# A change to a kernel

A Trainium2 kernel in Tile for eight cores. Each change is traced through the code before it is run; then its result is given, and at the end why.

## The inputs

From the reference program:

~~~python
kernel_name = 'mk_seq_postln_d1_jaxref_r8_bfee4a'
_drawn_inputs = setup_float32
def setup_float32(seed: int=0):
    np.random.seed(seed)
    _w = jnp.asarray
    def _L0_attn_setup():
        import jax, jax.numpy as jnp
        import numpy as np
        B, L, D, H = (2, 256, 128, 16)
        C = D // H
        SCALE = 1.0 / np.sqrt(D).astype(np.float32)
        key = jax.random.key(0)
        ks = jax.random.split(key, 5)
        return {'x': jax.random.normal(ks[0], (B, L, D), dtype=jnp.float32), 'w_qkv': jax.random.normal(ks[1], (3 * D, D), dtype=jnp.float32) * (1.0 / np.sqrt(D)), 'b_qkv': jax.random.normal(ks[2], (3 * D,), dtype=jnp.float32) * 0.02, 'w_o': jax.random.normal(ks[3], (D, D), dtype=jnp.float32) * (1.0 / np.sqrt(D)), 'b_o': jax.random.normal(ks[4], (D,), dtype=jnp.float32) * 0.02}
    _L0_attn_in = _L0_attn_setup()
    def _L0_ffn_setup():
        import jax, jax.numpy as jnp
        import numpy as np
        NUM_EXPERTS = 8
        N_EMBD = 128
        D_FF = 4 * N_EMBD
        B, S = (4, 256)
        key = jax.random.key(0)
        ks = jax.random.split(key, 6)
        x = jax.random.normal(ks[0], (B, S, N_EMBD), dtype=jnp.float32)
        gate_w = jax.random.normal(ks[1], (N_EMBD, NUM_EXPERTS), dtype=jnp.float32) * 0.02
        w1 = jax.random.normal(ks[2], (NUM_EXPERTS, N_EMBD, D_FF), dtype=jnp.float32) * 0.02
        b1 = jnp.zeros((NUM_EXPERTS, D_FF), dtype=jnp.float32)
        w2 = jax.random.normal(ks[3], (NUM_EXPERTS, D_FF, N_EMBD), dtype=jnp.float32) * 0.02
        b2 = jnp.zeros((NUM_EXPERTS, N_EMBD), dtype=jnp.float32)
        return {'x': x, 'gate_w': gate_w, 'w1': w1, 'b1': b1, 'w2': w2, 'b2': b2}
    _L0_ffn_in = _L0_ffn_setup()
    _d = {'L0_attn_x': _L0_attn_in['x'], 'L0_attn_w_qkv': _L0_attn_in['w_qkv'], 'L0_attn_b_qkv': _L0_attn_in['b_qkv'], 'L0_attn_w_o': _L0_attn_in['w_o'], 'L0_attn_b_o': _L0_attn_in['b_o'], 'L0_ffn_gate_w': _L0_ffn_in['gate_w'], 'L0_ffn_w1': _L0_ffn_in['w1'], 'L0_ffn_b1': _L0_ffn_in['b1'], 'L0_ffn_w2': _L0_ffn_in['w2'], 'L0_ffn_b2': _L0_ffn_in['b2']}
    _x0 = _d['L0_attn_x']
    _d['L0_attn_x'] = jax.random.normal(jax.random.fold_in(jax.random.key(0), 1), (8, 512, 128), dtype=_x0.dtype)
    del _x0
    return _d
def setup_float32(seed=0):
    import zlib
    import numpy as np
    out = dict(_drawn_inputs(seed))
    spreads = {'L0_ffn_b1': (0.0, 0.8), 'L0_ffn_b2': (0.0, 0.477)}
    factors = {'L0_attn_b_qkv': 4.89,
     'L0_attn_b_o': 5.421,
     'L0_ffn_gate_w': 3.068,
     'L0_ffn_w1': 6.179,
     'L0_ffn_w2': 5.617}
    for name, (base, spread) in spreads.items():
        noise = np.random.default_rng([zlib.crc32(name.encode()), seed]).standard_normal(out[name].shape)
        drawn = base * np.exp(spread * noise) if base else spread * noise
        out[name] = jnp.asarray(drawn.astype(out[name].dtype))
    for name, factor in factors.items():
        out[name] = (out[name] * factor).astype(out[name].dtype)
    return out
def setup_inputs():
    return {k: jnp.asarray(v).astype(jnp.bfloat16) for k, v in setup_float32(0).items()}
~~~

## The kernel

This version passes the check below.

~~~python
import numpy as np
import concourse.bass as bass
import concourse.tile as tile
from concourse import mybir
from concourse.libnrt import get_dma_mask_from_physical, PhysicalAddress, ArmIdentity
BF = mybir.dt.bfloat16
F16 = mybir.dt.float16
F32 = mybir.dt.float32
I32 = mybir.dt.int32
U32 = mybir.dt.uint32
AF = mybir.ActivationFunctionType
OP = mybir.AluOpType
AX = mybir.AxisListType
ET = mybir.EngineType
SCALE = float(1.0 / np.sqrt(128.0))
EPS = 1e-5
CAP = 96
NS = 3
CAPB = 64
SAFE = 36.0
def input_shard_spec():
    return {"L0_attn_x": (("core_a", "core_b", "hbm"), None, None)}
def phys_of(arm, logical):
    for k in range(128):
        a = ArmIdentity(arm.node_id_4 * 128 + k, n=512 if arm.node_id_4 else 128)
        if a.logical == logical:
            return k
    raise AssertionError
def kernel(tc, ins, outs):
    nc = tc.nc
    out = outs[0]
    x = ins["L0_attn_x"]
    wqkv, bqkv = ins["L0_attn_w_qkv"], ins["L0_attn_b_qkv"]
    wo, bo = ins["L0_attn_w_o"], ins["L0_attn_b_o"]
    gw, w1, b1, w2, b2 = (ins["L0_ffn_" + k] for k in ("gate_w", "w1", "b1", "w2", "b2"))
    ar = np.arange(128)
    cf = np.zeros((128, 3 * 128 + 4 + 8 + 8 + 8 + 4), np.float32)
    cf[:, 0:128] = np.eye(128)
    cf[:, 128:256] = ar[:, None] < ar[None, :]
    cf[:, 256:384] = (ar[:, None] // 8) == (ar[None, :] // 8)
    for i in range(4):
        cf[:, 384 + i] = ((ar // 8) % 4 == i)
    for e in range(8):
        cf[:, 388 + e] = ar + CAP * e
        cf[0, 396 + e] = CAP * e
        cf[0, 404 + e] = CAPB * e
    for b in range(4):
        cf[:, 412 + b] = ar + 128 * b
    cf_d = nc.inline_tensor(cf, name="constf")
    from contextlib import ExitStack
    with ExitStack() as st:
        P1 = st.enter_context(tc.tile_pool(name="p1", bufs=1))
        PW = st.enter_context(tc.tile_pool(name="pw", bufs=3))
        PP = st.enter_context(tc.tile_pool(name="pp", bufs=8))
        psS = st.enter_context(tc.tile_pool(name="psS", bufs=2, space=bass.MemoryType.PSUM))
        psN = st.enter_context(tc.tile_pool(name="psN", bufs=2, space=bass.MemoryType.PSUM))
        psM = st.enter_context(tc.tile_pool(name="psM", bufs=2, space=bass.MemoryType.PSUM))
        nc.scalar.preload_act_table_set("natural_log_exp_and_others")
        def T(shape, dt, name):
            return P1.tile(shape, dt, name=name)
        x_sb = T([128, 4, 128], BF, "x_sb")
        nc.sync.dma_start(out=x_sb[:], in_=x[0].rearrange("(p t) d -> p t d", p=128))
        wq_sb = T([128, 3, 128], BF, "wq_sb")
        nc.scalar.dma_start(out=wq_sb[:], in_=wqkv[:, :].rearrange("(t p) d -> p t d", p=128))
        bq_sb = T([128, 3], BF, "bq_sb")
        nc.sync.dma_start(out=bq_sb[:], in_=bqkv[:].rearrange("(t p) -> p t", p=128))
        cst = T([128, 416], F32, "cst")
        nc.sync.dma_start(out=cst[:], in_=cf_d[:, :])
        wo_sb = T([128, 128], BF, "wo_sb")
        nc.sync.dma_start(out=wo_sb[:], in_=wo[:, :])
        gw_sb = T([128, 8], BF, "gw_sb")
        nc.sync.dma_start(out=gw_sb[:], in_=gw[:, :])
        w1_sb = T([128, 8, 512], BF, "w1_sb")
        w10 = T([128, 8, 512], BF, "w10")
        nc.sync.dma_start(out=w1_sb[:], in_=w1[:, :, :].rearrange("e p f -> p e f"))
        nc.sync.dma_start(out=w10[:], in_=w1[:, 0:1, :].rearrange("e o f -> o e f").broadcast_to([128, 8, 512]))
        bo_sb = T([128, 1], BF, "bo_sb")
        nc.sync.dma_start(out=bo_sb[:], in_=bo[:].rearrange("(e o) -> e o", o=1))
        w1p = T([128, 8, 512], BF, "w1p")
        w2_sb = T([128, 8, 4, 128], BF, "w2_sb")
        b2_sb = T([8, 128], BF, "b2_sb")
        b2r = T([1, 8, 128], BF, "b2r")
        iof = T([128, 128], F32, "iof")
        idb = T([128, 128], BF, "idb")
        z32 = T([128, 512], BF, "z32")
        onz = T([128, 4, 32], BF, "onz")
        vz = T([128, 4, 4, 128], BF, "vz")
        mhalf = T([128, 2], F32, "mhalf")
        ebase = T([128, 8], F32, "ebase")
        onesb = T([128, 128], BF, "onesb")
        ones16 = T([128, 128], F16, "ones16")
        onr = T([128, 128], BF, "onr")
        iota8 = T([128, 8], U32, "iota8")
        iosl = T([128, 8 * CAP], F16, "iosl")
        sid = T([128, 8, 128], F16, "sid")
        sidB = T([128, 4, 128], F16, "sidB")
        posB = T([128, 128], F16, "posB")
        land = T([128, 8, 4, 128], BF, "land")
        bqf = T([128, 3], F32, "bqf")
        def transp(dst, srcs, copy, pool=None, tag="m"):
            ps = (pool or psM).tile([128, 512], BF, name="ps_t", tag=tag)
            for n, s in enumerate(srcs):
                nc.tensor.transpose(ps[:, n * 128:(n + 1) * 128], s, idb[:])
            copy(dst, ps[:, 0:128 * len(srcs)])
        x1b = T([128, 5, 128], BF, "x1b")
        xT = T([128, 512], BF, "xT")
        wT = T([128, 384], BF, "wT")
        qT = T([128, 512], BF, "qT")
        kT = T([128, 512], BF, "kT")
        kTm = T([128, 4, 512], BF, "kTm")
        def proj(k):
            ps = psM.tile([128, 512], F32, name="ps_q", tag="m")
            nc.tensor.matmul(ps[:], lhsT=wT[:, k * 128:(k + 1) * 128], rhs=xT[:], start=True, stop=True)
            return ps
        with tc.manual_schedule(engines={ET.Activation, ET.PE, ET.DVE, ET.Pool}):
            nc.gpsimd.iota(iof[:], pattern=[[1, 128]], base=0, channel_multiplier=-1, allow_small_or_imprecise_dtypes=True)
            nc.vector.memset(z32[:], 0.0)
            nc.vector.tensor_scalar(idb[:], iof[:], 0.0, None, op0=OP.is_equal)
            warm = psS.tile([128, 2, 512], F32, name="S")
            for k in range(8):
                nc.tensor.matmul(warm[:, k % 2, :], lhsT=z32[:, 0:128], rhs=z32[:], start=True, stop=True)
            nc.gpsimd.memset(vz[:].rearrange("p a b c -> p (a b c)").bitcast(U32), 0)
            nc.gpsimd.tensor_copy(bqf[:], bq_sb[:])
            nc.vector.memset(onz[:], 0.0)
            for i in range(4):
                nc.vector.memset(onz[:, i, 8 * i:8 * i + 8], 1.0)
            nc.vector.memset(mhalf[:], -0.5)
            nc.vector.memset(ebase[:], float(np.e))
            nc.vector.memset(onesb[:], 1.0)
            nc.vector.memset(ones16[:], 1.0)
            nc.vector.memset(x1b[:, :, 0:1], 1.0)
            nc.vector.memset(onr[:], 0.0)
            nc.vector.memset(onr[0:1, :], 1.0)
            nc.vector.memset(onr[32:33, :], 1.0)
            transp(xT[:], [x_sb[:, t, :] for t in range(4)], nc.vector.tensor_copy, psN, "nd")
            transp(wT[:, 128:256], [wq_sb[:, 1, :]], nc.scalar.copy)
            transp(wT[:, 0:128], [wq_sb[:, 0, :]], nc.scalar.copy, psN, "nd")
            psk = proj(1)
            psq = proj(0)
            nc.vector.tensor_scalar(kTm[:, 0, :], psk[:], bqf[:, 1:2], cst[:, 384:385], op0=OP.add, op1=OP.mult)
            nc.scalar.activation(qT[:], psq[:], AF.Identity, bias=bqf[:, 0:1])
            nc.scalar.activation(kT[:], psk[:], AF.Identity, bias=bqf[:, 1:2])
            transp(wT[:, 256:384], [wq_sb[:, 2, :]], nc.vector.tensor_copy)
        nc.sync.dma_start(out=w2_sb[:], in_=w2[:, :, :].rearrange("e (c p) d -> p e c d", p=128))
        nc.sync.dma_start(out=b2_sb[:], in_=b2[:, :])
        nc.sync.dma_start(out=b2r[:], in_=b2[:, :].rearrange("(o e) d -> o e d", o=1))
        def keep_warm(nd, n, first=False):
            for k in range(n):
                nc.tensor.matmul(nd[:, 256:512], lhsT=z32[:, 0:128], rhs=z32[:, 0:256], start=first, stop=first,
                                 skip_group_check=True)
        def v_proj():
            psv = psM.tile([128, 512], F32, name="ps_v", tag="m")
            for mc in range(4):
                sl = slice(mc * 128, (mc + 1) * 128)
                nc.tensor.matmul(psv[:, sl], lhsT=xT[:, sl], rhs=wT[:, 256:384], start=True, stop=True)
            for i in range(4):
                src = psv[:].rearrange("p (m j c) -> p m j c", m=4, j=4)[:, :, :, 8 * i:8 * i + 8]
                dst = vz[:, i].rearrange("p m (j c) -> p m j c", j=4)[:, :, :, 8 * i:8 * i + 8]
                nc.vector.tensor_copy(dst, src)
                if i < 3:
                    nc.vector.tensor_scalar(kTm[:, i + 1, :], kT[:], cst[:, 385 + i:386 + i], None, op0=OP.mult)
        WG = T([128, 136], BF, "WG")
        WGl = T([128, 8], BF, "WGl")
        XG = T([128, 136], BF, "XG")
        brow = T([128, 136], BF, "brow")
        csn = T([128, 8], F32, "csn")
        trib = T([128, 128], BF, "trib")
        blkb = T([128, 128], BF, "blkb")
        id16 = T([128, 128], F16, "id16")
        baser = T([128, 2, 8], BF, "baser")
        flag = T([128, 1], I32, "flag")
        fb = T([128, 1], F32, "fb")
        sq = T([128, 2, 512], BF, "sq")
        mm = T([128, 2], F32, "mm")
        bd = T([128, 1], F32, "bd")
        def pool_w1(es):
            for e in es:
                nc.gpsimd.tensor_tensor(w1p[:, e, :], w1_sb[:, e, :], w10[:, e, :], op=OP.subtract)
        def pool_a():
            nc.gpsimd.memset(brow[:], 0.0)
            nc.gpsimd.tensor_scalar(XG[:, 0:128], cst[:, 0:128], 2.0, None, op0=OP.mult)
            nc.gpsimd.tensor_scalar(XG[:, 128:136], gw_sb[:], 2.0, None, op0=OP.mult)
            nc.gpsimd.iota(iota8[:], pattern=[[1, 8]], base=0, channel_multiplier=0, allow_small_or_imprecise_dtypes=True)
            nc.gpsimd.iota(iosl[:], pattern=[[1, 8 * CAP]], base=0, channel_multiplier=0, allow_small_or_imprecise_dtypes=True)
            nc.gpsimd.iota(sid[:], pattern=[[CAP, 8], [0, 128]], base=0, channel_multiplier=1, allow_small_or_imprecise_dtypes=True)
            nc.gpsimd.iota(sidB[:], pattern=[[128, 4], [0, 128]], base=0, channel_multiplier=1, allow_small_or_imprecise_dtypes=True)
            nc.gpsimd.tensor_copy(trib[:], cst[:, 128:256])
            nc.gpsimd.tensor_copy(baser[:].rearrange("p a b -> p (a b)"), cst[:, 396:412])
            nc.gpsimd.tensor_copy(id16[:], cst[:, 0:128])
            nc.gpsimd.tensor_copy(blkb[:], cst[:, 256:384])
            nc.gpsimd.tensor_tensor(sq[:, 0, :], qT[:], qT[:], op=OP.mult)
            nc.gpsimd.tensor_tensor(sq[:, 1, :], kT[:], kT[:], op=OP.mult)
            pool_w1(range(6))
        def pool_b():
            pool_w1(range(6, 8))
            nc.sync.dma_start(out=w1p[0:1], in_=b1[:, :].rearrange("(o e) f -> o e f", o=1))
        def pool_c():
            nc.gpsimd.memset(land[:].rearrange("p a b c -> p (a b c)").bitcast(U32), 0)
        def derived_a():
            transp(WG[:, 0:128], [wo_sb[:]], nc.vector.tensor_copy)
            psg = psM.tile([128, 16], F32, name="ps_wg", tag="m")
            nc.tensor.matmul(psg[:, 0:8], lhsT=wo_sb[:], rhs=gw_sb[:], start=True, stop=True)
            nc.tensor.matmul(psg[:, 8:16], lhsT=onesb[:], rhs=gw_sb[:], start=True, stop=True)
            nc.vector.tensor_copy(WG[:, 128:136], psg[:, 0:8])
            nc.vector.tensor_tensor(WGl[:], psg[:, 0:8], WG[:, 128:136], op=OP.subtract)
            nc.vector.tensor_scalar(csn[:], psg[:, 8:16], -1.0, None, op0=OP.mult)
        def derived_b():
            psb = psM.tile([1, 136], F32, name="ps_br", tag="m")
            kw = dict(skip_group_check=True)
            nc.tensor.matmul(psb[:, 0:128], lhsT=bo_sb[:], rhs=idb[:], start=True, stop=False, **kw)
            nc.tensor.matmul(psb[:, 128:136], lhsT=bo_sb[:], rhs=gw_sb[:], start=False, stop=False, **kw)
            nc.tensor.matmul(psb[:, 128:136], lhsT=bq_sb[:, 2:3], rhs=WGl[:], start=False, stop=False, **kw)
            nc.tensor.matmul(psb[:], lhsT=bq_sb[:, 2:3], rhs=WG[:], start=False, stop=True, **kw)
            nc.vector.tensor_copy(brow[0:1, :], psb[:])
            nc.vector.tensor_tensor(brow[32:33, :], psb[:], brow[0:1, :], op=OP.subtract)
        def guard(n):
            ps = psM.tile([128, 512], F32, name="ps_bd", tag="m")
            nc.tensor.matmul(ps[:], lhsT=blkb[:], rhs=sq[:, n, :], start=True, stop=True)
            nc.vector.tensor_reduce(mm[:, n:n + 1], ps[:], axis=AX.X, op=OP.max)
            if n == 1:
                nc.vector.tensor_tensor(bd[:], mm[:, 0:1], mm[:, 1:2], op=OP.mult)
        def guard_diag():
            db = T([128, 128], BF, "db")
            nc.vector.tensor_scalar(db[:], idb[:], bd[:], None, op0=OP.mult)
            return db
        def guard_flag(db):
            ps2 = psM.tile([128, 128], F32, name="ps_bd2", tag="m")
            nc.tensor.matmul(ps2[:], lhsT=onesb[:], rhs=db[:], start=True, stop=True)
            bm = T([128, 1], F32, "bm")
            nc.vector.tensor_reduce(bm[:], ps2[:], axis=AX.X, op=OP.max)
            nc.vector.tensor_scalar(fb[:], bm[:], (SAFE / SCALE) ** 2, None, op0=OP.is_gt)
        headsT = T([128, 512], BF, "headsT")
        x1 = T([128, 5, 128], F32, "x1")
        pw_ = T([128, 5], F32, "pw_")
        oh = T([128, 5, 8], BF, "oh")
        yo = T([128, 4, 128], BF, "yo")
        perm = T([128, NS, 8 * CAP], BF, "perm")
        posT = T([128, NS * 128], F16, "posT")
        permB = T([128, 512], BF, "permB")
        permTB = T([128, 4, 128], BF, "permTB")
        xsB = T([128, 512], BF, "xsB")
        ysB = T([128, 4, 128], BF, "ysB")
        def qk(u):
            c, i, jp = u // 8, (u // 2) % 4, u % 2
            S = psS.tile([128, 2, 512], F32, name="S")
            for mc in range(4):
                for hh in range(2):
                    r = slice(32 * (2 * jp + hh), 32 * (2 * jp + hh) + 32)
                    nc.tensor.matmul(S[:, hh, mc * 128:(mc + 1) * 128], lhsT=kTm[r, i, mc * 128:(mc + 1) * 128],
                                     rhs=qT[r, c * 128:(c + 1) * 128], start=True, stop=True,
                                     tile_position=(32 * (2 * jp + hh), 0))
            pt = PP.tile([128, 2, 512], BF, name="pt")
            nc.scalar.activation(pt[:], S[:], AF.Exp, scale=SCALE)
            return pt
        def av(nd, i, pts):
            kw = dict(skip_group_check=True)
            for mc in range(4):
                for dn in range(2):
                    for j in range(4):
                        r = slice(32 * j, 32 * j + 32)
                        nc.tensor.matmul(nd[r, dn * 128:(dn + 1) * 128],
                                         lhsT=onz[:, i, :] if dn else vz[:, i, mc, r],
                                         rhs=pts[j // 2][:, j % 2, mc * 128:(mc + 1) * 128],
                                         start=(i == 0 and mc == 0 and dn == 0), stop=(i == 3 and mc == 3),
                                         tile_position=(0, 32 * j), **kw)
        def norm_rc(nd):
            rc = PW.tile([128, 128], F32, name="rc")
            nc.vector.reciprocal(rc[:], nd[:, 128:256])
            return rc
        def norm_mul(t, nd, rc):
            nc.vector.tensor_tensor(headsT[:, t * 128:(t + 1) * 128], nd[:, 0:128], rc[:], op=OP.mult)
        def z_mm(t, xt=None, ht=None, pool=None, tag="m"):
            sl = slice(t * 128, (t + 1) * 128)
            xt = xT[:, sl] if xt is None else xt
            ht = headsT[:, sl] if ht is None else ht
            pz = (pool or psM).tile([128, 136], F32, name="ps_z", tag=tag)
            kw = dict(skip_group_check=True)
            nc.tensor.matmul(pz[:], lhsT=xt, rhs=XG[:], start=True, stop=False, **kw)
            nc.tensor.matmul(pz[:], lhsT=onr[:], rhs=brow[:], start=False, stop=False, **kw)
            nc.tensor.matmul(pz[:, 128:136], lhsT=ht, rhs=WGl[:], start=False, stop=False, **kw)
            nc.tensor.matmul(pz[:], lhsT=ht, rhs=WG[:], start=False, stop=True, **kw)
            return pz
        def ln_stats(src, mv=None, rs=None):
            bs = PW.tile([128, 6], F32, name="bs")
            nc.vector.bn_stats(bs[:], src)
            mv = PW.tile([128, 2], F32, name="mv") if mv is None else mv
            nc.vector.bn_aggr(mv[:], bs[:])
            ve = PW.tile([128, 1], F32, name="ve")
            nc.vector.tensor_scalar(ve[:], mv[:, 1:2], EPS, None, op0=OP.add)
            rs = PW.tile([128, 1], F32, name="rs") if rs is None else rs
            nc.gpsimd.tensor_tensor(rs[:], ve[:], mhalf[:, 0:1], op=OP.pow)
            return mv, rs
        def onehot(t, pz, mv):
            L = PW.tile([128, 8], F32, name="L")
            nc.vector.scalar_tensor_tensor(L[:], csn[:], mv[:, 0:1], pz[:, 128:136], op0=OP.mult, op1=OP.add)
            mx = PW.tile([128, 8], F32, name="mx")
            nc.vector.max(mx[:], L[:])
            ix = PW.tile([128, 8], U32, name="ix")
            nc.vector.max_index(ix[:], mx[:], L[:])
            nc.vector.tensor_tensor(oh[:, t, :], iota8[:], ix[:, 0:1].broadcast_to([128, 8]), op=OP.is_equal)
            return L, mx
        def x1_out(t, pz, mv, rs, which):
            dst, lo = (x1b, 1) if which == 0 else (x1, 0)
            nc.vector.tensor_scalar(dst[:, t, lo:128], pz[:, lo:128], mv[:, 0:1], rs[:], op0=OP.subtract, op1=OP.mult)
        def prob_pow(L, mx, rs):
            Ls = PW.tile([128, 8], F32, name="Ls")
            nc.vector.tensor_scalar(Ls[:], L[:], mx[:, 0:1], rs[:], op0=OP.subtract, op1=OP.mult)
            ex = PW.tile([128, 8], F32, name="ex")
            nc.gpsimd.tensor_tensor(ex[:], ebase[:], Ls[:], op=OP.pow)
            return ex
        def prob_sum(t, ex):
            sm = PW.tile([128, 1], F32, name="sm")
            nc.vector.reduce_sum(sm[:], ex[:], axis=AX.X)
            nc.vector.reciprocal(pw_[:, t:t + 1], sm[:])
        def post_dve(t, pz):
            mv, rs = ln_stats(pz[:, 0:128])
            L, mx = onehot(t, pz, mv)
            x1_out(t, pz, mv, rs, 0)
            x1_out(t, pz, mv, rs, 1)
            return prob_pow(L, mx, rs)
        def rank_mm(t):
            pk = psM.tile([128, 8], F32, name="ps_k", tag="m")
            nc.tensor.matmul(pk[:], lhsT=onr[:], rhs=baser[:, t // NS, :], start=True, stop=False)
            for tt in range(t % NS):
                nc.tensor.matmul(pk[:], lhsT=onesb[:], rhs=oh[:, tt, :], start=False, stop=False)
            nc.tensor.matmul(pk[:], lhsT=trib[:], rhs=oh[:, t, :], start=False, stop=True)
            return pk
        def rank_dve(t, pk):
            jk = PW.tile([128, 8], F32, name="jk")
            pos = PW.tile([128, 1], F32, name="pos")
            nc.vector.scalar_tensor_tensor(jk[:], pk[:], 1.0, oh[:, t, :], op0=OP.mult, op1=OP.mult, accum_out=pos[:])
            if t < NS:
                nc.vector.tensor_scalar(perm[:, t, :], iosl[:], pos[:], None, op0=OP.is_equal)
            else:
                nc.vector.tensor_scalar(permB[:], iosl[:, 0:512], pos[:], None, op0=OP.is_equal)
            dp = PW.tile([128, 128], F16, name="dp")
            nc.vector.tensor_scalar(dp[:], id16[:], pos[:], None, op0=OP.mult)
            return dp
        def pos_mm(dp):
            pp = psM.tile([128, 128], F32, name="ps_p", tag="m")
            nc.tensor.matmul(pp[:], lhsT=ones16[:], rhs=dp[:], start=True, stop=True)
            return pp
        def pos_bc(t, pp):
            sl = slice(t * 128, (t + 1) * 128)
            nc.vector.tensor_copy(posT[:, sl], pp[:])
        def build_permT(t):
            sl = slice(128 * t, 128 * t + 128)
            pb = posT[0:CAP, sl].rearrange("p (o n) -> p o n", o=1).broadcast_to([CAP, 8, 128])
            nc.vector.tensor_tensor(permT[0:CAP, :, sl], pb, sid[0:CAP], op=OP.is_equal)
        xs = T([128, 8 * CAP], BF, "xs")
        permT = T([128, 8, NS * 128], BF, "permT")
        H = 4 * CAP
        def gather_mm(h):
            ps = psM.tile([128, H], F32, name="ps_g", tag="m")
            for t in range(NS):
                nc.tensor.matmul(ps[:], lhsT=x1b[:, t, :], rhs=perm[:, t, h * H:(h + 1) * H],
                                 start=(t == 0), stop=(t == NS - 1))
            return ps
        def gather_ev(h, ps):
            nc.scalar.copy(xs[:, h * H:(h + 1) * H], ps[:])
        def count_mm(ts):
            ps = psM.tile([128, 8], F32, name="ps_c", tag="m")
            for t in ts:
                nc.tensor.matmul(ps[:], lhsT=onesb[:], rhs=oh[:, t, :], start=(t == ts[0]), stop=(t == ts[-1]))
            return ps
        fb2 = T([128, 1], F32, "fb2")
        def overflow(ps, cap, prev, dst):
            cm = PW.tile([128, 1], F32, name="cm")
            nc.vector.tensor_reduce(cm[:], ps[:], axis=AX.X, op=OP.max)
            nc.vector.tensor_scalar(dst[:], cm[:], float(cap), prev[:], op0=OP.is_gt, op1=OP.max)
        def gather_b():
            ps = psM.tile([128, 512], F32, name="ps_g", tag="m")
            nc.tensor.matmul(ps[:], lhsT=x1b[:, 3, :], rhs=permB[:], start=True, stop=True)
            for k in range(2):
                sl = slice(256 * k, 256 * k + 256)
                nc.vector.tensor_copy(xsB[:, sl], ps[:, sl])
        def permT_b(dp):
            pp = psM.tile([128, 128], F32, name="ps_p", tag="m")
            nc.tensor.matmul(pp[:], lhsT=ones16[:], rhs=dp[:], start=True, stop=True)
            nc.vector.tensor_copy(posB[:], pp[:])
            pb = posB[:].rearrange("p (o n) -> p o n", o=1).broadcast_to([128, 4, 128])
            nc.vector.tensor_tensor(permTB[:], pb, sidB[:], op=OP.is_equal)
        def ffn1_b(k):
            S = psS.tile([128, 2, 512], F32, name="S")
            for e in range(4):
                for c in range(4):
                    o = (e % 2) * 256 + c * 64
                    nc.tensor.matmul(S[:, e // 2, o:o + 64], lhsT=w1p[:, 4 * k + e, c * 128:(c + 1) * 128],
                                     rhs=xsB[:, (4 * k + e) * 64:(4 * k + e) * 64 + 64], start=True, stop=True)
            h = PP.tile([128, 2, 512], BF, name="pt")
            nc.scalar.activation(h[:], S[:], AF.Gelu)
            return h
        def ffn2_b(ps, k, h):
            for q in range(2):
                r = slice(64 * q, 64 * q + 64)
                nc.tensor.matmul(ps[r, :, :], lhsT=onesb[0:1, 0:64], rhs=b2r[0:1, 4 * k + q:4 * k + 4:2, :],
                                 start=True, stop=False, tile_position=(0, 64 * q), skip_group_check=True)
            for e in range(4):
                q = 64 * (e % 2)
                for c in range(4):
                    o = (e % 2) * 256 + c * 64
                    nc.tensor.matmul(ps[q:q + 64, e // 2, :], lhsT=h[:, e // 2, o:o + 64],
                                     rhs=w2_sb[:, 4 * k + e, c, :], start=False, stop=(c == 3),
                                     tile_position=(0, q), skip_group_check=True)
            nc.vector.tensor_copy(ysB[:, 2 * k:2 * k + 2, :], ps[:])
        def combine_b(ps):
            for b in range(4):
                nc.tensor.matmul(ps, lhsT=permTB[:, b, :], rhs=ysB[:, b, :], start=(b == 0), stop=(b == 3))
            nc.vector.scalar_tensor_tensor(acc3[:], ps, pw_[:, 3:4], x1[:, 3, :], op0=OP.mult, op1=OP.add)
        hs = T([128, 8, 4, CAP], BF, "hs")
        def ffn1_sparse(e2):
            S = psS.tile([128, 2, 512], F32, name="S")
            for k in range(2):
                e = 2 * e2 + k
                for c in range(4):
                    nc.tensor.matmul(S[:, k, c * CAP:(c + 1) * CAP], lhsT=w1p[:, e, c * 128:(c + 1) * 128],
                                     rhs=xs[:, e * CAP:(e + 1) * CAP], start=True, stop=True)
            nc.scalar.activation(hs[:, 2 * e2:2 * e2 + 2].rearrange("p a b c -> p a (b c)"), S[:, :, 0:4 * CAP], AF.Gelu)
        ysb = T([128, 8, 128], BF, "ysb")
        def ffn2_sparse_mm(ps, h, ks):
            if ks[0] == 0:
                nc.tensor.matmul(ps[0:CAP].rearrange("p a b -> p (a b)"), lhsT=onesb[0:1, 0:CAP],
                                 rhs=b2r[0:1, 4 * h:4 * h + 4, :].rearrange("p a b -> p (a b)"), start=True, stop=False,
                                 skip_group_check=True)
            for k in ks:
                e = 4 * h + k
                for c in range(4):
                    nc.tensor.matmul(ps[0:CAP, k, :], lhsT=hs[:, e, c, :], rhs=w2_sb[:, e, c, :],
                                     start=False, stop=(c == 3), skip_group_check=True)
        def ffn2_sparse_ev(ps, h, copy):
            copy(ysb[0:CAP, 4 * h:4 * h + 4, :], ps[0:CAP])
        def combine_ps():
            return psS.tile([128, 2, 512], F32, name="S")
        def combine_mm(t, ps):
            for e in range(8):
                nc.tensor.matmul(ps, lhsT=permT[0:CAP, e, t * 128:(t + 1) * 128], rhs=ysb[0:CAP, e, :],
                                 start=(e == 0), stop=(e == 7))
            return ps
        def combine_acc(t, ps):
            a = PW.tile([128, 128], F32, name="acc_s")
            nc.vector.scalar_tensor_tensor(a[:], ps, pw_[:, t:t + 1], x1[:, t, :], op0=OP.mult, op1=OP.add)
            return a
        def ln_group(accs):
            n = len(accs)
            mv = PW.tile([128, n, 2], F32, name="mvg")
            bs = [PW.tile([128, 6], F32, name="bs") for _ in accs]
            for k, a in enumerate(accs):
                nc.vector.bn_stats(bs[k][:], a[:])
            for k in range(n):
                nc.vector.bn_aggr(mv[:, k, :], bs[k][:])
            ve = PW.tile([128, n], F32, name="veg")
            nc.vector.tensor_scalar(ve[:], mv[:, :, 1], EPS, None, op0=OP.add)
            rs = PW.tile([128, n], F32, name="rsg")
            nc.gpsimd.tensor_tensor(rs[:], ve[:], mhalf[:, 0:n], op=OP.pow)
            return [(mv[:, k, :], rs[:, k:k + 1]) for k in range(n)]
        def final_out(dst, a, mv, rs, eng=None):
            (eng or nc.vector).tensor_scalar(dst, a[:], mv[:, 0:1], rs, op0=OP.subtract, op1=OP.mult)
        x1T = T([128, 128], BF, "x1T")
        def x1_transpose(t):
            ps = psM.tile([128, 128], BF, name="ps_xt", tag="m")
            nc.tensor.transpose(ps[:], x1b[:, t, :], idb[:])
            nc.vector.tensor_copy(x1T[:], ps[:])
        def ffn1_dense(e2):
            S = psS.tile([128, 2, 512], F32, name="S")
            for k in range(2):
                e = e2 * 2 + k
                for c in range(4):
                    nc.tensor.matmul(S[:, k, c * 128:(c + 1) * 128], lhsT=w1p[:, e, c * 128:(c + 1) * 128],
                                     rhs=x1T[:], start=True, stop=True)
            h = PP.tile([128, 2, 512], BF, name="pt")
            nc.scalar.activation(h[:], S[:], AF.Gelu)
            return h
        acc3 = T([128, 128], F32, "acc3")
        mv3 = T([128, 2], F32, "mv3")
        rs3 = T([128, 1], F32, "rs3")
        def dense_init(t):
            G = PW.tile([128, 8], F32, name="G")
            nc.vector.tensor_scalar(G[:], oh[:, t, :], pw_[:, t:t + 1], None, op0=OP.mult)
            psg = psM.tile([8, 128], F32, name="ps_gt", tag="m")
            nc.tensor.transpose(psg[:], G[:], cst[:, 0:128])
            GT = PW.tile([8, 128], BF, name="GT")
            nc.vector.tensor_copy(GT[:], psg[:])
            psb = psM.tile([128, 128], F32, name="ps_b", tag="m")
            nc.tensor.matmul(psb[:], lhsT=GT[:], rhs=b2_sb[:], start=True, stop=True)
            acc = acc3
            nc.vector.tensor_tensor(acc[:], psb[:], x1[:, t, :], op=OP.add)
            return G, acc
        def ffn2_dense_mm(e2, h):
            psy = psM.tile([128, 2, 128], F32, name="ps_y", tag="m")
            for k in range(2):
                for c in range(4):
                    nc.tensor.matmul(psy[:, k, :], lhsT=h[:, k, c * 128:(c + 1) * 128], rhs=w2_sb[:, 2 * e2 + k, c, :],
                                     start=(c == 0), stop=(c == 3))
            return psy
        def ffn2_dense_acc(e2, psy, G, acc):
            for k in range(2):
                e = 2 * e2 + k
                nc.vector.scalar_tensor_tensor(acc[:], psy[:, k, :], G[:, e:e + 1], acc[:], op0=OP.mult, op1=OP.add)
        def ffn2_dense(e2, h, G, acc):
            ffn2_dense_acc(e2, ffn2_dense_mm(e2, h), G, acc)
        def exact_tile(t):
            qf = T([128, 128], BF, "qf")
            nc.vector.tensor_copy(qf[:], qT[:, bass.ds(t * 128, 128)])
            xf = T([128, 128], BF, "xf")
            nc.vector.tensor_copy(xf[:], xT[:, bass.ds(t * 128, 128)])
            ph = psM.tile([128, 128], F32, name="ps_h", tag="m")
            for j in range(4):
                for i in range(4):
                    r = slice(32 * j, 32 * j + 32)
                    d0 = 32 * j + 8 * i
                    S = psS.tile([128, 2, 512], F32, name="S")
                    nc.tensor.matmul(S[:, 0, :], lhsT=qf[r, :], rhs=kTm[r, i, :], start=True, stop=True,
                                     tile_position=(32 * j, 0))
                    m = PW.tile([128, 1], F32, name="em")
                    nc.vector.reduce_max(m[:], S[:, 0, :], axis=AX.X)
                    nm = PW.tile([128, 1], F32, name="enm")
                    nc.vector.tensor_scalar(nm[:], m[:], -SCALE, None, op0=OP.mult)
                    pe = PP.tile([128, 2, 512], BF, name="pt")
                    dn = PW.tile([128, 1], F32, name="edn")
                    nc.scalar.activation(pe[:, 0, :], S[:, 0, :], AF.Exp, bias=nm[:], scale=SCALE, accum_out=dn[:])
                    rd = PW.tile([128, 1], F32, name="erd")
                    nc.vector.reciprocal(rd[:], dn[:])
                    nc.vector.tensor_scalar(pe[:, 0, :], pe[:, 0, :], rd[:], None, op0=OP.mult)
                    pst = psM.tile([128, 512], BF, name="ps_et", tag="m")
                    for mc in range(4):
                        nc.tensor.transpose(pst[:, mc * 128:(mc + 1) * 128], pe[:, 0, mc * 128:(mc + 1) * 128], idb[:])
                    nc.vector.tensor_copy(pe[:, 1, :], pst[:])
                    for mc in range(4):
                        nc.tensor.matmul(ph[:, d0:d0 + 8], lhsT=pe[:, 1, mc * 128:(mc + 1) * 128],
                                         rhs=vz[:, i, mc, d0:d0 + 8], start=(mc == 0), stop=(mc == 3))
            hb = PW.tile([128, 128], BF, name="hb")
            nc.vector.tensor_copy(hb[:], ph[:])
            hf = T([128, 128], BF, "hf")
            transp(hf[:], [hb[:]], nc.vector.tensor_copy)
            prob_sum(4, post_dve(4, z_mm(4, xf[:], hf[:])))
            x1_transpose(4)
            G, acc = dense_init(4)
            for e2 in range(4):
                ffn2_dense(e2, ffn1_dense(e2), G, acc)
            yt = T([128, 128], BF, "yt")
            ln_stats(acc[:], mv3, rs3)
            final_out(yt[:], acc, mv3, rs3[:])
            nc.vector.tensor_copy(yo[:, bass.ds(t, 1), :].rearrange("p o d -> p (o d)"), yt[:])
        def exact_all():
            with tc.For_i(0, 4, 1) as t:
                exact_tile(t)
        with tc.manual_schedule(engines={ET.Activation, ET.PE, ET.DVE, ET.Pool}):
            nds, ex, dp = {}, {}, {}
            def new_nd(c):
                nds[c] = psN.tile([128, 512], F32, name="nd", tag="nd")
                return nds[c]
            pts = {0: qk(0), 1: qk(1)}
            pool_a()
            v_proj()
            keep_warm(new_nd(0), 6, True)
            def attn_qk(u):
                if u < 32:
                    pts[u] = qk(u)
            def attn_av(P):
                c, i = P // 4, P % 4
                av(nds[c], i, (pts.pop(2 * P), pts.pop(2 * P + 1)))
            warm_n = {0: 4, 2: 0, 3: 0}
            for P in range(15):
                c, i = P // 4 - 1, P % 4
                attn_qk(2 * P + 2)
                if i == 0 and P > 0:
                    new_nd(P // 4)
                if P == 1:
                    derived_b()
                if P in (2, 3):
                    guard(P - 2)
                if P == 5:
                    guard_flag(db)
                if c >= 0 and i == 2:
                    dp[c] = rank_dve(c, rank_mm(c))
                    prob_sum(c, ex[c])
                if c >= 0 and i == 3:
                    pos_bc(c, pos_mm(dp[c]))
                keep_warm(nds[P // 4], warm_n.get(P, 2), i == 0)
                attn_qk(2 * P + 3)
                attn_av(P)
                if P == 0:
                    derived_a()
                if i == 3:
                    norm_mul(P // 4, nds[P // 4], norm_rc(nds[P // 4]))
                if c >= 0 and i == 0:
                    ex[c] = post_dve(c, z_mm(c))
                    if c == 0:
                        pool_b()
                    if c == 1:
                        pool_c()
                if P in (9, 13):
                    build_permT(c - 1)
                if P == 3:
                    db = guard_diag()
            attn_av(15)
            rc3 = norm_rc(nds[3])
            gather_ev(0, gather_mm(0))
            gather_ev(1, gather_mm(1))
            norm_mul(3, nds[3], rc3)
            pp2 = pos_mm(dp[2])
            cn = count_mm(range(NS))
            pz = z_mm(3, None, None, psN, "nd")
            pos_bc(2, pp2)
            overflow(cn, CAP, fb, fb2)
            ffn1_sparse(0)
            ffn1_sparse(1)
            mv, rs = ln_stats(pz[:, 0:128])
            L, mx = onehot(3, pz, mv)
            x1_out(3, pz, mv, rs, 0)
            ffn1_sparse(2)
            ys0 = psN.tile([128, 4, 128], F32, name="ps_ys", tag="nd")
            ffn2_sparse_mm(ys0, 0, (0, 1))
            dpB = rank_dve(3, rank_mm(3))
            ffn1_sparse(3)
            gather_b()
            ex3 = prob_pow(L, mx, rs)
            x1_out(3, pz, mv, rs, 1)
            ffn2_sparse_mm(ys0, 0, (2, 3))
            hB = [ffn1_b(0)]
            ffn2_sparse_ev(ys0, 0, nc.scalar.copy)
            hB.append(ffn1_b(1))
            permT_b(dpB)
            build_permT(2)
            ys1 = psN.tile([128, 4, 128], F32, name="ps_ys", tag="nd")
            ffn2_sparse_mm(ys1, 1, (0, 1, 2, 3))
            overflow(count_mm([3]), CAPB, fb2, flag)
            ffn2_sparse_ev(ys1, 1, nc.scalar.copy)
            ffn2_b(psM.tile([128, 2, 128], F32, name="ps_y3", tag="m"), 0, hB[0])
            prob_sum(3, ex3)
            ffn2_b(psM.tile([128, 2, 128], F32, name="ps_y3", tag="m"), 1, hB[1])
            cb0 = combine_ps()
            a0 = combine_acc(0, combine_mm(0, cb0[:, 0, 0:128]))
            a1 = combine_acc(1, combine_mm(1, cb0[:, 1, 0:128]))
            f0, f1 = ln_group([a0, a1])
            cb1 = combine_ps()
            combine_mm(2, cb1[:, 1, 0:128])
            combine_b(cb1[:, 0, 0:128])
            a2 = combine_acc(2, cb1[:, 1, 0:128])
            f2 = ln_stats(a2[:])
            final_out(yo[:, 0, :], a0, *f0, nc.gpsimd)
            final_out(yo[:, 1, :], a1, *f1)
            ln_stats(acc3[:], mv3, rs3)
            final_out(yo[:, 2, :], a2, f2[0], f2[1][:])
            rv = nc.values_load(flag[0:1, 0:1], min_val=0, max_val=1, skip_runtime_bounds_check_because="0 or 1 by is_gt")
            with tc.If(rv > 0, preferred_fallthrough_block=False):
                exact_all()
            final_out(yo[:, 3, :], acc3, mv3, rs3[:])
        with tc.collective(replica_groups=[list(range(8))], shared_outs=[land[:]], sems=1) as cc:
            (sem,) = cc.sems
            for arm in tc.SwitchCoreId([ET.Pool], n=128):
                rank = arm.logical % 8
                base = arm.logical - rank
                root = phys_of(arm, base)
                if rank != 0:
                    pa = PhysicalAddress.from_phys(root)
                    cc.remote_dma(land[:, rank], yo[:], remote_sem=sem, pid=pa.pnc, routing_id=pa.rid,
                                  dma_engine_mask=get_dma_mask_from_physical(int(arm) % 128, root))
                else:
                    cc.wait_entry_barrier(synchronizes=[land[:]])
                    inc = 0
                    for r in range(1, 8):
                        inc += bin(get_dma_mask_from_physical(phys_of(arm, base + r), int(arm) % 128)).count("1")
                    cc.wait_inc(sem, inc, acquire=[land[:]])
        ov = out[:, :, :].rearrange("r (p t) d -> p r t d", p=128)
        nc.sync.dma_start(out=ov[:, 0], in_=yo[:])
        nc.scalar.dma_start(out=ov[:, 1:8], in_=land[:, 1:8])
~~~

## The check

Each version is built for the chip and then run in the instruction-level simulator with its race detector on. The run must end, and the outputs must be finite and agree with the reference within bounds. A version can fail by a data race, a semaphore race, a deadlock, NaN or inf, wrong values, a read of memory that it has not written, or a refusal by the build. The simulator fills memory that was never written with NaN and refuses most reads of bytes that still belong to an earlier tile. Tile gives a tile its slot at its first write; tiles of one tag take their slots in the order in which the code first writes them, while other ready work may be reordered; a deadlock over slots is found when the kernel is built.

## Change 1, to the kernel above

~~~diff
--- before.py
+++ after.py
@@ -79,13 +79,14 @@
         w1p = T([128, 8, 512], BF, "w1p")
         w2_sb = T([128, 8, 4, 128], BF, "w2_sb")
         b2_sb = T([8, 128], BF, "b2_sb")
-        b2r = T([1, 8, 128], BF, "b2r")
+        b2bc = T([128, 8, 128], BF, "b2bc")
+        one0 = T([128, 128], BF, "one0")
         iof = T([128, 128], F32, "iof")
         idb = T([128, 128], BF, "idb")
         z32 = T([128, 512], BF, "z32")
         onz = T([128, 4, 32], BF, "onz")
         vz = T([128, 4, 4, 128], BF, "vz")
-        mhalf = T([128, 2], F32, "mhalf")
+        mhalf = T([128, 3], F32, "mhalf")
         ebase = T([128, 8], F32, "ebase")
         onesb = T([128, 128], BF, "onesb")
         ones16 = T([128, 128], F16, "ones16")
@@ -97,6 +98,7 @@
         posB = T([128, 128], F16, "posB")
         land = T([128, 8, 4, 128], BF, "land")
         bqf = T([128, 3], F32, "bqf")
+        bm0 = T([128, 1], F32, "bm0")
         def transp(dst, srcs, copy, pool=None, tag="m"):
             ps = (pool or psM).tile([128, 512], BF, name="ps_t", tag=tag)
             for n, s in enumerate(srcs):
@@ -108,17 +110,15 @@
         qT = T([128, 512], BF, "qT")
         kT = T([128, 512], BF, "kT")
         kTm = T([128, 4, 512], BF, "kTm")
-        def proj(k):
-            ps = psM.tile([128, 512], F32, name="ps_q", tag="m")
-            nc.tensor.matmul(ps[:], lhsT=wT[:, k * 128:(k + 1) * 128], rhs=xT[:], start=True, stop=True)
-            return ps
         with tc.manual_schedule(engines={ET.Activation, ET.PE, ET.DVE, ET.Pool}):
             nc.gpsimd.iota(iof[:], pattern=[[1, 128]], base=0, channel_multiplier=-1, allow_small_or_imprecise_dtypes=True)
             nc.vector.memset(z32[:], 0.0)
             nc.vector.tensor_scalar(idb[:], iof[:], 0.0, None, op0=OP.is_equal)
             warm = psS.tile([128, 2, 512], F32, name="S")
-            for k in range(8):
-                nc.tensor.matmul(warm[:, k % 2, :], lhsT=z32[:, 0:128], rhs=z32[:], start=True, stop=True)
+            def warm_up(n, w):
+                for _ in range(n):
+                    nc.tensor.matmul(warm[:, 0, 0:w], lhsT=z32[:, 0:128], rhs=z32[:, 0:w], start=True, stop=True)
+            warm_up(4, 512)
             nc.gpsimd.memset(vz[:].rearrange("p a b c -> p (a b c)").bitcast(U32), 0)
             nc.gpsimd.tensor_copy(bqf[:], bq_sb[:])
             nc.vector.memset(onz[:], 0.0)
@@ -130,20 +130,31 @@
             nc.vector.memset(ones16[:], 1.0)
             nc.vector.memset(x1b[:, :, 0:1], 1.0)
             nc.vector.memset(onr[:], 0.0)
+            nc.vector.memset(one0[:], 0.0)
+            nc.vector.memset(one0[0:1, :], 1.0)
             nc.vector.memset(onr[0:1, :], 1.0)
             nc.vector.memset(onr[32:33, :], 1.0)
+            nc.gpsimd.tensor_tensor(bm0[:], bqf[:, 1:2], cst[:, 384:385], op=OP.mult)
             transp(xT[:], [x_sb[:, t, :] for t in range(4)], nc.vector.tensor_copy, psN, "nd")
+            warm_up(1, 256)
             transp(wT[:, 128:256], [wq_sb[:, 1, :]], nc.scalar.copy)
             transp(wT[:, 0:128], [wq_sb[:, 0, :]], nc.scalar.copy, psN, "nd")
-            psk = proj(1)
-            psq = proj(0)
-            nc.vector.tensor_scalar(kTm[:, 0, :], psk[:], bqf[:, 1:2], cst[:, 384:385], op0=OP.add, op1=OP.mult)
-            nc.scalar.activation(qT[:], psq[:], AF.Identity, bias=bqf[:, 0:1])
-            nc.scalar.activation(kT[:], psk[:], AF.Identity, bias=bqf[:, 1:2])
-            transp(wT[:, 256:384], [wq_sb[:, 2, :]], nc.vector.tensor_copy)
+            warm_up(2, 256)
+            psk = [psM.tile([128, 256], F32, name="ps_k0", tag="m") for _ in range(2)]
+            for h in range(2):
+                nc.tensor.matmul(psk[h][:], lhsT=wT[:, 128:256], rhs=xT[:, 256 * h:256 * h + 256], start=True, stop=True)
+            psq = psN.tile([128, 512], F32, name="ps_q", tag="nd")
+            nc.tensor.matmul(psq[:], lhsT=wT[:, 0:128], rhs=xT[:], start=True, stop=True)
+            warm_up(4, 256)
+            nc.vector.tensor_scalar(kTm[:, 0, 0:256], psk[0][:], bqf[:, 1:2], cst[:, 384:385], op0=OP.add, op1=OP.mult)
+            nc.scalar.activation(kTm[:, 0, 256:512], psk[1][:], AF.Identity, bias=bm0[:], scale=cst[:, 384:385])
+            nc.scalar.activation(qT[:, 0:128], psq[:, 0:128], AF.Identity, bias=bqf[:, 0:1])
+            for h in range(2):
+                nc.vector.tensor_scalar(kT[:, 256 * h:256 * h + 256], psk[h][:], bqf[:, 1:2], None, op0=OP.add)
+            transp(wT[:, 256:384], [wq_sb[:, 2, :]], nc.vector.tensor_copy, psN, "nd")
         nc.sync.dma_start(out=w2_sb[:], in_=w2[:, :, :].rearrange("e (c p) d -> p e c d", p=128))
         nc.sync.dma_start(out=b2_sb[:], in_=b2[:, :])
-        nc.sync.dma_start(out=b2r[:], in_=b2[:, :].rearrange("(o e) d -> o e d", o=1))
+        nc.sync.dma_start(out=b2bc[:], in_=b2[:, :].rearrange("(o e) d -> o e d", o=1).broadcast_to([128, 8, 128]))
         def keep_warm(nd, n, first=False):
             for k in range(n):
                 nc.tensor.matmul(nd[:, 256:512], lhsT=z32[:, 0:128], rhs=z32[:, 0:256], start=first, stop=first,
@@ -153,12 +164,14 @@
             for mc in range(4):
                 sl = slice(mc * 128, (mc + 1) * 128)
                 nc.tensor.matmul(psv[:, sl], lhsT=xT[:, sl], rhs=wT[:, 256:384], start=True, stop=True)
+            nc.vector.tensor_scalar(kTm[:, 1, :], kT[:], cst[:, 385:386], None, op0=OP.mult)
             for i in range(4):
                 src = psv[:].rearrange("p (m j c) -> p m j c", m=4, j=4)[:, :, :, 8 * i:8 * i + 8]
                 dst = vz[:, i].rearrange("p m (j c) -> p m j c", j=4)[:, :, :, 8 * i:8 * i + 8]
                 nc.vector.tensor_copy(dst, src)
-                if i < 3:
-                    nc.vector.tensor_scalar(kTm[:, i + 1, :], kT[:], cst[:, 385 + i:386 + i], None, op0=OP.mult)
+                if i < 2:
+                    nc.vector.tensor_scalar(kTm[:, i + 2, :], kT[:], cst[:, 386 + i:387 + i], None, op0=OP.mult)
+            nc.vector.tensor_scalar(qT[:, 128:512], psq[:, 128:512], bqf[:, 0:1], None, op0=OP.add)
         WG = T([128, 136], BF, "WG")
         WGl = T([128, 8], BF, "WGl")
         XG = T([128, 136], BF, "XG")
@@ -325,7 +338,9 @@
                 nc.tensor.matmul(pk[:], lhsT=onesb[:], rhs=oh[:, tt, :], start=False, stop=False)
             nc.tensor.matmul(pk[:], lhsT=trib[:], rhs=oh[:, t, :], start=False, stop=True)
             return pk
-        def rank_dve(t, pk):
+        def rank_dve(t, pk, fill=None):
+            if fill:
+                fill()
             jk = PW.tile([128, 8], F32, name="jk")
             pos = PW.tile([128, 1], F32, name="pos")
             nc.vector.scalar_tensor_tensor(jk[:], pk[:], 1.0, oh[:, t, :], op0=OP.mult, op1=OP.mult, accum_out=pos[:])
@@ -393,7 +408,7 @@
         def ffn2_b(ps, k, h):
             for q in range(2):
                 r = slice(64 * q, 64 * q + 64)
-                nc.tensor.matmul(ps[r, :, :], lhsT=onesb[0:1, 0:64], rhs=b2r[0:1, 4 * k + q:4 * k + 4:2, :],
+                nc.tensor.matmul(ps[r, :, :], lhsT=one0[:, 0:64], rhs=b2bc[:, 4 * k + q:4 * k + 4:2, :],
                                  start=True, stop=False, tile_position=(0, 64 * q), skip_group_check=True)
             for e in range(4):
                 q = 64 * (e % 2)
@@ -417,11 +432,11 @@
                                      rhs=xs[:, e * CAP:(e + 1) * CAP], start=True, stop=True)
             nc.scalar.activation(hs[:, 2 * e2:2 * e2 + 2].rearrange("p a b c -> p a (b c)"), S[:, :, 0:4 * CAP], AF.Gelu)
         ysb = T([128, 8, 128], BF, "ysb")
+        def b2_mm(ps, h):
+            nc.tensor.matmul(ps[0:CAP].rearrange("p a b -> p (a b)"), lhsT=one0[:, 0:CAP],
+                             rhs=b2bc[:, 4 * h:4 * h + 4, :].rearrange("p a b -> p (a b)"), start=True, stop=False,
+                             skip_group_check=True)
         def ffn2_sparse_mm(ps, h, ks):
-            if ks[0] == 0:
-                nc.tensor.matmul(ps[0:CAP].rearrange("p a b -> p (a b)"), lhsT=onesb[0:1, 0:CAP],
-                                 rhs=b2r[0:1, 4 * h:4 * h + 4, :].rearrange("p a b -> p (a b)"), start=True, stop=False,
-                                 skip_group_check=True)
             for k in ks:
                 e = 4 * h + k
                 for c in range(4):
@@ -455,6 +470,10 @@
             return [(mv[:, k, :], rs[:, k:k + 1]) for k in range(n)]
         def final_out(dst, a, mv, rs, eng=None):
             (eng or nc.vector).tensor_scalar(dst, a[:], mv[:, 0:1], rs, op0=OP.subtract, op1=OP.mult)
+        def final_act(dst, a, mv, rs):
+            nm = PW.tile([128, 1], F32, name="nm")
+            nc.vector.scalar_tensor_tensor(nm[:], mv[:, 0:1], -1.0, rs, op0=OP.mult, op1=OP.mult)
+            nc.scalar.activation(dst, a[:], AF.Identity, bias=nm[:], scale=rs)
         x1T = T([128, 128], BF, "x1T")
         def x1_transpose(t):
             ps = psM.tile([128, 128], BF, name="ps_xt", tag="m")
@@ -550,8 +569,8 @@
                 nds[c] = psN.tile([128, 512], F32, name="nd", tag="nd")
                 return nds[c]
             pts = {0: qk(0), 1: qk(1)}
+            v_proj()
             pool_a()
-            v_proj()
             keep_warm(new_nd(0), 6, True)
             def attn_qk(u):
                 if u < 32:
@@ -593,54 +612,53 @@
                     build_permT(c - 1)
                 if P == 3:
                     db = guard_diag()
+            nc.scalar.preload_act_table_set("gelu_and_others")
             attn_av(15)
             rc3 = norm_rc(nds[3])
             gather_ev(0, gather_mm(0))
             gather_ev(1, gather_mm(1))
             norm_mul(3, nds[3], rc3)
-            pp2 = pos_mm(dp[2])
-            cn = count_mm(range(NS))
+            pos_bc(2, pos_mm(dp[2]))
             pz = z_mm(3, None, None, psN, "nd")
-            pos_bc(2, pp2)
-            overflow(cn, CAP, fb, fb2)
             ffn1_sparse(0)
             ffn1_sparse(1)
+            ys0 = psN.tile([128, 4, 128], F32, name="ps_ys", tag="nd")
+            b2_mm(ys0, 0)
             mv, rs = ln_stats(pz[:, 0:128])
             L, mx = onehot(3, pz, mv)
             x1_out(3, pz, mv, rs, 0)
             ffn1_sparse(2)
-            ys0 = psN.tile([128, 4, 128], F32, name="ps_ys", tag="nd")
-            ffn2_sparse_mm(ys0, 0, (0, 1))
-            dpB = rank_dve(3, rank_mm(3))
+            dpB = rank_dve(3, rank_mm(3), lambda: x1_out(3, pz, mv, rs, 1))
             ffn1_sparse(3)
             gather_b()
             ex3 = prob_pow(L, mx, rs)
-            x1_out(3, pz, mv, rs, 1)
-            ffn2_sparse_mm(ys0, 0, (2, 3))
-            hB = [ffn1_b(0)]
+            overflow(count_mm(range(NS)), CAP, fb, fb2)
+            ffn2_sparse_mm(ys0, 0, (0, 1, 2, 3))
+            hB = [ffn1_b(0), ffn1_b(1)]
             ffn2_sparse_ev(ys0, 0, nc.scalar.copy)
-            hB.append(ffn1_b(1))
+            ys1 = psN.tile([128, 4, 128], F32, name="ps_ys", tag="nd")
+            b2_mm(ys1, 1)
+            ffn2_sparse_mm(ys1, 1, (0, 1, 2, 3))
+            ffn2_sparse_ev(ys1, 1, nc.scalar.copy)
             permT_b(dpB)
             build_permT(2)
-            ys1 = psN.tile([128, 4, 128], F32, name="ps_ys", tag="nd")
-            ffn2_sparse_mm(ys1, 1, (0, 1, 2, 3))
-            overflow(count_mm([3]), CAPB, fb2, flag)
-            ffn2_sparse_ev(ys1, 1, nc.scalar.copy)
+            cnB = count_mm([3])
             ffn2_b(psM.tile([128, 2, 128], F32, name="ps_y3", tag="m"), 0, hB[0])
+            overflow(cnB, CAPB, fb2, flag)
             prob_sum(3, ex3)
             ffn2_b(psM.tile([128, 2, 128], F32, name="ps_y3", tag="m"), 1, hB[1])
             cb0 = combine_ps()
+            cb1 = combine_ps()
             a0 = combine_acc(0, combine_mm(0, cb0[:, 0, 0:128]))
+            combine_b(cb1[:, 0, 0:128])
             a1 = combine_acc(1, combine_mm(1, cb0[:, 1, 0:128]))
-            f0, f1 = ln_group([a0, a1])
-            cb1 = combine_ps()
-            combine_mm(2, cb1[:, 1, 0:128])
-            combine_b(cb1[:, 0, 0:128])
-            a2 = combine_acc(2, cb1[:, 1, 0:128])
+            f0, f3, f1 = ln_group([a0, acc3, a1])
+            a2 = combine_acc(2, combine_mm(2, cb1[:, 1, 0:128]))
+            final_act(yo[:, 0, :], a0, *f0)
+            final_act(yo[:, 1, :], a1, *f1)
+            nc.vector.tensor_copy(mv3[:], f3[0])
+            nc.vector.tensor_copy(rs3[:], f3[1])
             f2 = ln_stats(a2[:])
-            final_out(yo[:, 0, :], a0, *f0, nc.gpsimd)
-            final_out(yo[:, 1, :], a1, *f1)
-            ln_stats(acc3[:], mv3, rs3)
             final_out(yo[:, 2, :], a2, f2[0], f2[1][:])
             rv = nc.values_load(flag[0:1, 0:1], min_val=0, max_val=1, skip_runtime_bounds_check_because="0 or 1 by is_gt")
             with tc.If(rv > 0, preferred_fallthrough_block=False):
~~~

### Trace

1. Diff in order.
- Names: `b2r` [1,8,128] becomes `b2bc` [128,8,128]; `one0`, `bm0` are new; `mhalf` widens to 3 columns.
- `proj` goes; `warm_up` rewrites `warm` in pieces.
- Prologue: K in two 256-column psM tiles (`psk`), Q in a psN tile (`psq`), the V-weight transpose in psN; `kTm[:,0]` split DVE/ACT; `qT` split, columns 128:512 written in `v_proj`.
- `b2bc` load by broadcast DMA; `v_proj` reordered; `rank_dve` gains `fill`.
- `ffn2_b` and new `b2_mm` use `one0` x `b2bc`.
- `final_act` is new; `v_proj` precedes `pool_a`.
- Tail: a Gelu table preload, moved `overflow`, `ys0`/`ys1`, `x1_out`; `ln_group` of three; copies into `mv3`, `rs3`.

2. PSUM tags in the prologue. Banks: S 2x2, nd 2, m 2, eight in all as before. Tag "nd": xT transpose (#1), wT[0:128] (#2), `psq` (#3), wT[256:384] (#4), `new_nd(0)` (#5). #3 needs #1 freed, and the xT copy on DVE precedes. #4 needs #2 freed by `nc.scalar.copy`, which also precedes. Could #5 hang because `psq` is still to be read? Its last reader is `nc.vector.tensor_scalar(qT[:, 128:512], psq[:, 128:512], ...)` at the end of `v_proj`. That call is before `keep_warm(new_nd(0), 6, True)`. The DVE operations ahead of it need only psv, whose matmuls stand on PE before the keep-warm matmuls. Whichever slot #5 takes, no cycle arises.

3. Tag "m": wT[128:256] transpose, `psk[0]`, `psk[1]`, then psv. `psk[1]` reuses the transpose's slot after the ACT copy that the K matmul needs anyway. psv needs `psk[0]` or `psk[1]` released; their last readers are the two `kT` halves on DVE, issued before `wT[:, 256:384]` is copied. psv's matmuls also need that copy. Order is consistent.

4. Bank sharing. `psk[1]` is read by ACT (`kTm[:, 0, 256:512]`) and by DVE (`kT`); `psq` by ACT (0:128) and DVE (128:512). Two readers on one bank and quadrant collide according to the Trainium skill's PSUM page. Both pairs are within one tile, where same-bank accesses of two engines are serialized by generated waits. `psk[0]` has only DVE readers.

5. Values of the split. DVE half: (k + b)·mask. ACT half: scale·k + bias with scale mask and `bm0` = b·mask, the same number. `bm0` is computed on Pool from `bqf`, copied on Pool earlier, and `cst`; both are SBUF. An ACTIVATE takes [128,1] scale and bias operands, so the form is legal.

6. Readers of `qT`. `qk(0)` and `qk(1)` have c=0 and i=0: `qT[:, 0:128]` and `kTm[:, 0]`, both written in the first block. `qk(2)` at P=0 has i=1, and `kTm[:, 1]` is the first DVE write of `v_proj`. i=2 and i=3 come from the loop: i=0 gives index 2 with `cst[:, 386:387]`, i=1 gives index 3 with 387:388; masks match indices. `qk(8)` (P=3, 2P+2) reads columns 128:256, written in `v_proj`. Pool's `sq` reads all of `qT`; had `pool_a` stayed first it would have read unwritten columns. The diff places `v_proj()` above `pool_a()`, so the write is traced first.

7. `warm` keeps one S slot; `warm_up` writes bank 0 only, all before `qk(0)`. `qk(0)` takes the other slot and `qk(1)` the released one.

8. Bias through `b2bc`. Is any of the 128 contracted rows unwritten? `broadcast_to([128, 8, 128])` fills every partition, and `one0` is zeroed whole and then set to 1 in row 0. The product is b2 exactly once. Shapes: `b2bc[:, 4k+q:4k+4:2, :]` gives two experts, [128,2,128]; output [64,2,128] at column tile 64q. For k=1, q=1 that is experts 5 and 7, matching e odd in `q = 64 * (e % 2)`, `e // 2`. `b2_mm` writes 96 x 512 fp32, one bank, with start=True; expert matmuls use start=False after it. Nothing else starts a group in that bank between.

9. Tail "nd": `nds[2]`, `nds[3]`, pz, `ys0`, `ys1`. pz takes the slot `norm_mul(2)` freed; `ys0` takes that of `nds[3]`, freed by `norm_mul(3)` before. `ys1` needs pz freed: its last reader is now the `fill` lambda, `x1_out(3, pz, mv, rs, 1)`, inside `rank_dve`. That stands before `b2_mm(ys1, 1)`, and pk's matmuls precede on PE, so DVE does not wait on a later PE instruction.

10. Tail "m": two gathers, pp, pk, ps_g, ps_c, pp, `cnB`, y3, y3. With `cnB` held, the first y3 uses pp's slot, freed by the posB copy in `permT_b`. `ffn2_b`'s evacuation is then followed by `overflow(cnB...)`, so the second y3 has a slot. `fb2` is written by the first overflow before it is `prev` of the second; `fb` comes from P=5.

11. Tag "S": four `ffn1_sparse`, two `ffn1_b`, cb0, cb1. The last two take the slots of the `ffn1_b` tiles, freed by their Gelu reads. cb0's two results lie in separate banks, as do cb1's; DVE reading one half does not meet PE writing the other. `permT` for t=2 is built before `combine_mm(2)`; t=0,1 at P=9 and 13; `pw_[:, 3]` and `x1[:, 3]` precede `combine_b`.

12. `ln_group` of three: three live `bs` tiles with PW bufs=3. Do they exhaust the tag? Older ones are released by their `bn_aggr`, and the later `ln_stats(a2[:])` asks only after all three aggregates. `mhalf[:, 0:n]` with n=3 is in range and all -0.5. Result order `f0, f3, f1` matches [a0, acc3, a1].

13. `final_act`: nm = (mean·-1)·rs, then rs·a + nm = (a - mean)·rs. Operands are SBUF. Identity is in every table set by the ScalarE page of the Trainium skill, and "gelu_and_others" is a named set. The preload follows the last Exp of the loop, `qk(31)` at P=14. Exp in `exact_tile` needs another set, for which the build places loads. Whether the preload call is accepted inside a manual schedule is not shown by the printed lines.

14. `mv3` and `rs3` are copied before the If, so `exact_tile` may overwrite them and `final_out(yo[:, 3, :]...)` reads either version, written in both paths. SBUF growth is a few hundred bytes, `b2r` having reserved the same 2 KiB per partition.

15. Weighing: no certain fault is found. The riskiest new access is the late `psq` read that writes `qT[:, 128:512]`; it is closed by `v_proj()` preceding both `pool_a()` and `new_nd(0)`. The remaining doubt is the mid-schedule table preload. The forecast is a pass.

Verdict before the run: it passes the check (chance of passing: 88 in 100).

### Result

The version passed the check.

## Why change 1 passed

A near version deadlocked:

~~~text
concourse.bass_interp.DeadlockException: Deadlock detected!
Tile ps_k_1436 (needed by I-1437, InstMatmult from kernel.py::336) is waiting for a slot of tag 'm' of pool 'psM' (bufs=2); all of that tag's slots are held by ps_c_1406, ps_p_1404.
If the tiles on a line above must be live at the same time, raise bufs= for their tag or give some of them another tag.
Core 0, ins I-1438, InstMatmult from kernel.py::339 deadlocked waiting for instruction I-1437, InstMatmult from kernel.py::336 to start in instruction I-1438
Core 0, ins I-1442, InstTensorScalarPtr from kernel.py::346 deadlocked waiting for instruction I-1438, InstMatmult from kernel.py::339 to complete in instruction I-1442
[cut]
~~~

From that version to this one:

~~~diff
--- before.py
+++ after.py
@@ -570,6 +570,6 @@
                 return nds[c]
             pts = {0: qk(0), 1: qk(1)}
+            v_proj()
             pool_a()
-            v_proj()
             keep_warm(new_nd(0), 6, True)
             def attn_qk(u):
@@ -619,4 +619,5 @@
             gather_ev(1, gather_mm(1))
             norm_mul(3, nds[3], rc3)
+            pos_bc(2, pos_mm(dp[2]))
             pz = z_mm(3, None, None, psN, "nd")
             ffn1_sparse(0)
@@ -624,6 +625,4 @@
             ys0 = psN.tile([128, 4, 128], F32, name="ps_ys", tag="nd")
             b2_mm(ys0, 0)
-            pp2 = pos_mm(dp[2])
-            cn = count_mm(range(NS))
             mv, rs = ln_stats(pz[:, 0:128])
             L, mx = onehot(3, pz, mv)
@@ -634,6 +633,5 @@
             gather_b()
             ex3 = prob_pow(L, mx, rs)
-            pos_bc(2, pp2)
-            overflow(cn, CAP, fb, fb2)
+            overflow(count_mm(range(NS)), CAP, fb, fb2)
             ffn2_sparse_mm(ys0, 0, (0, 1, 2, 3))
             hB = [ffn1_b(0), ffn1_b(1)]
~~~

The place most easily broken is tag "m" of `psM`, with two slots, around `rank_mm(3)`. In the passing version the two gather tiles are drained by `gather_ev`, and `pos_bc(2, pos_mm(dp[2]))` has DVE empty the position tile before `pk` is asked for. The count tile first appears in `overflow(count_mm(range(NS)), CAP, fb, fb2)`, after `rank_dve` and `gather_b`. So a slot is free when `pk` is first written.

The near version wrote `pp2 = pos_mm(dp[2])` and `cn = count_mm(range(NS))` ahead of the rank, and read them only in `pos_bc(2, pp2)` and `overflow(cn, CAP, fb, fb2)` after `gather_b()`. The message says exactly this: `ps_k_1436`, needed by I-1437, waits while `ps_c_1406` and `ps_p_1404` hold all slots of "m". I-1438 waits for I-1437 to start, and I-1442 waits for I-1438; I-1442 is likely a `rank_dve` instruction that reads `pk`. Under the manual schedule DVE keeps code order, so the draining reads stand behind that stalled one.

The rule comes from the message and the code: of the slots that a later tile waits for, at least one must be freed by work that does not stand behind that wait. It was a build-time deadlock, so that version gave no program for a chip. The diff also moves `v_proj()` above `pool_a()`, the order that step 6 relies on; the message does not concern it.

The trace in hindsight. The forecast was right. Step 10 decided it: it lists tag "m" in the true order, but tests only the last three tiles (`cnB` and the two `ps_y3`). It never says that at most one of the position tile and the count tile may be undrained when `pk` asks for its slot, which is where the near version deadlocked, and step 15 names the `psq` read as riskiest instead.

Step 2 is false in "need only psv": the three `kTm` writes in `v_proj` read `kT` and `cst`, and the `vz` copies follow the Pool memset. Those producers come earlier, so its conclusion stands.

The result settles the doubt of step 13 about the preload: the build accepted it. Whether the test's run took the `exact_all` branch is not shown.

To carry over. When PSUM reads are moved later in a manually scheduled kernel, list every tile of the tag between a tile's write and its draining read. With two slots, two undrained tiles deadlock if their reads stand behind an instruction that needs a third.
